# A change to a kernel

A Trainium2 kernel in Tile. Each change is traced through the code before it is run; then its result is given, and at the end why.

## The inputs

From the reference program:

~~~python
kernel_name = 'mk_decoder_preln_d2_seqx_r4_bdb4b0'
~~~

The reference program's inputs, by name, type and shape:

~~~text
x: float32 [32, 128, 256]
ctx_1024: float32 [32, 128, 256]
L0_attn_Wq: float32 [256, 256]
L0_attn_bq: float32 [256]
L0_attn_Wk: float32 [256, 256]
L0_attn_bk: float32 [256]
L0_attn_Wv: float32 [256, 256]
L0_attn_bv: float32 [256]
L0_xattn_W_Q: float32 [16, 256, 16]
L0_xattn_W_K: float32 [16, 256, 16]
L0_xattn_W_V: float32 [16, 256, 16]
L0_xattn_g_w: float32 [256, 256]
L0_xattn_g_b: float32 [256]
L0_xattn_out_w: float32 [256, 256]
L0_xattn_out_b: float32 [256]
L0_ffn_Wg: float32 [256, 8]
L0_ffn_W1: float32 [8, 256, 512]
L0_ffn_W2: float32 [8, 256, 512]
L0_ffn_W3: float32 [8, 512, 256]
L1_attn_omega_proj_w: float32 [2016, 256]
L1_attn_omega_proj_b: float32 [2016]
L1_attn_omega_out_w: float32 [256, 64]
L1_attn_omega_out_b: float32 [256]
L1_attn_vq_proj_in_w: float32 [64, 256]
L1_attn_vq_proj_in_b: float32 [64]
L1_attn_vq_proj_out_w: float32 [256, 64]
L1_attn_vq_proj_out_b: float32 [256]
L1_attn_codebook: float32 [64, 64]
L1_attn_omega_mix: float32 []
L1_attn_vq_mix: float32 []
L1_attn_norm_w: float32 [256]
L1_xattn_Wq: float32 [256, 256]
L1_xattn_bq: float32 [256]
L1_xattn_Wk: float32 [256, 16]
L1_xattn_bk: float32 [16]
L1_xattn_Wv: float32 [256, 16]
L1_xattn_bv: float32 [16]
L1_ffn_routing_W: float32 [8, 256]
L1_ffn_expert_bias: float32 [8]
L1_ffn_sW1: float32 [256, 128]
L1_ffn_sb1: float32 [128]
L1_ffn_sW2: float32 [128, 256]
L1_ffn_sb2: float32 [256]
L1_ffn_rW1: float32 [8, 256, 128]
L1_ffn_rb1: float32 [8, 128]
L1_ffn_rW2: float32 [8, 128, 256]
L1_ffn_rb2: float32 [8, 256]
~~~

## The kernel

This version passes the check below. Parts that the changes do not touch are left out, as marked.

~~~python
from contextlib import ExitStack
import concourse.bass as bass
from concourse import mybir
from concourse._compat import with_exitstack
from concourse.masks import make_identity
F32 = mybir.dt.float32
I32 = mybir.dt.int32
AF = mybir.ActivationFunctionType
ALU = mybir.AluOpType
AX = mybir.AxisListType
P = 128
B = 32
D = 256
NC = D // P
GB = 4
NG = B // GB
GT = GB * P
H = 16
HD = 16
E = 8
FF0 = 512
NF0 = FF0 // P
OM = 64
NBLK = 2 * B + E - 1
# ... lines 25 to 30 stand in the diff
NORM_EPS = 1e-12
ROWS = dict(
    A_bq=(0, 256), E_bv=(256, 16), F_eb=(272, 8), F_sb2=(280, 256), D_vib=(536, 64), D_vob=(600, 256),
)
N_ROWS1, N_ROWS = 272, 856
COLS = dict(A_bk=(0, 2), A_bv=(2, 2), E_bk=(4, 1), F_rb1=(5, 8), F_sb1=(13, 1), E_bq=(14, 4),
# ... lines 37 to 39 left out
N_WB = 1424
class K:
    def __init__(self, ctx, tc, ins, out):
        self.ctx, self.tc, self.nc, self.ins, self.out = ctx, tc, tc.nc, ins, out
        nc = self.nc
        self.const = const = ctx.enter_context(tc.tile_pool(name="const", bufs=1))
        self.ps = ctx.enter_context(
            tc.tile_pool(name="ps", bufs=4, space=bass.MemoryType.PSUM)
        )
        self.lnp = ctx.enter_context(tc.tile_pool(name="ln", bufs=2))
        self.n = 0
        self.x = [const.tile([P, GB, D], F32, name=f"x{g}", tag=f"x{g}") for g in range(NG)]
        self.load_x(0)
        self.rows = self.load("rows", [1, N_ROWS1])
        self.cols = self.load("cols", [P, N_COLS])
        self.ident = const.tile([P, P], F32, name="ident", tag="ident")
        make_identity(nc, self.ident)
        self.ones = const.tile([1, P], F32, name="ones", tag="ones")
        nc.vector.memset(self.ones, 1.0)
        self.mhalf = const.tile([P, GB * H], F32, name="mhalf", tag="mhalf")
        nc.vector.memset(self.mhalf, -0.5)
        self.half = const.tile([P, GB * E], F32, name="half", tag="half")
        nc.vector.memset(self.half, 0.5)
        self.kp = [
            const.tile([P, GT], F32, name=f"kp{g}", tag=f"kp{g}") for g in range(NG)
        ]
        self.vp = [
            const.tile([P, GB, 2 * HD], F32, name=f"vp{g}", tag=f"vp{g}") for g in range(NG)
        ]
        for t in self.vp:
            nc.gpsimd.memset(t[:, :, HD:], 0.0)
            nc.gpsimd.memset(t[:, :, HD : HD + 1], 1.0)
    def load(self, name, shape):
        t = self.const.tile(shape, F32, name=f"w_{name}", tag=f"w_{name}")
        self.nc.sync.dma_start(out=t, in_=self.ins[name])
        return t
    def load_x(self, g):
        src = self.ins["x"].rearrange("b p d -> p b d")
# ... lines 78 to 81 left out
        self.wg0 = self.load("wg0", [P, NC, E])
        self.tri = self.load("tri", [P, E, E])
    def load_late(self):
        self.const = self.ctx.enter_context(self.tc.tile_pool(name="late", bufs=1))
        self.rows2 = self.load("rows2", [1, N_ROWS - N_ROWS1])
        self.wE = self.load("wE", [P, NC, 2 * D])
        self.wr1 = self.load("wr1", [P, NC, E])
        self.rw1 = self.load("rw1", [P, E, NC, P])
        self.rw2 = self.load("rw2", [P, E, D])
        self.sw1 = self.load("sw1", [P, NC, P])
        self.sw2 = self.load("sw2", [P, D])
        self.rb2 = self.load("rb2", [E, D])
    def row(self, name):
        o, n = ROWS[name]
        if o < N_ROWS1:
            return self.rows[0:1, o : o + n]
# ... lines 98 to 101 left out
    def wb(self, name, c):
        o, n = WB[name]
        return self.wB[:, c, o : o + n]
    def bank(self, shape, tag="m"):
        self.n += 1
        return self.ps.tile(shape, F32, name=f"ps{self.n}", tag=tag)
    def rsqrt(self, out, in_, n):
        self.nc.gpsimd.tensor_tensor(out, in_, self.mhalf[: in_.shape[0], 0:n], ALU.pow)
    def bias_mm(self, out, name, m=P, stop=True):
        self.nc.tensor.matmul(out, lhsT=self.ones[0:1, 0:m], rhs=self.row(name), start=False, stop=stop)
    def project(self, out, xT, w, i, bias=None):
        for c in range(NC):
            self.nc.tensor.matmul(
                out, lhsT=xT[:, c, i * P : (i + 1) * P], rhs=w(c),
                start=c == 0, stop=c == NC - 1 and bias is None,
# ... lines 117 to 130 stand in the diff
        nc.vector.tensor_scalar_add(ve, mv[:, :, 1], LN_EPS)
# ... lines 132 to 138 stand in the diff
        nc = self.nc
        for c in range(NC):
            pt = self.bank([P, GB, P])
            for i in range(GB):
                nc.tensor.transpose(pt[:, i, :], h[:, i, c * P : (c + 1) * P], self.ident)
            to = out[:, c, :].rearrange("p (i t) -> p i t", i=GB)
            if c == 0:
                nc.scalar.copy(to, pt)
            else:
                nc.vector.tensor_copy(to, pt)
        return out
    def ranks(self, pool, v):
        nc = self.nc
        by_e = v.unsqueeze(3).to_broadcast([P, GB, E, E])
        by_j = v.unsqueeze(2).to_broadcast([P, GB, E, E])
        gt = pool.tile([P, GB, E, E], F32, name="rk_gt")
        eq = pool.tile([P, GB, E, E], F32, name="rk_eq")
        rank = pool.tile([P, GB, E], F32, name="rk")
        nc.vector.tensor_tensor(gt, by_j, by_e, ALU.is_gt)
        nc.vector.tensor_tensor(eq, by_j, by_e, ALU.is_equal)
        nc.vector.tensor_mul(eq, eq, self.tri.unsqueeze(1).to_broadcast([P, GB, E, E]))
# ... lines 160 to 166 stand in the diff
        tc.tile_pool(name="a2", bufs=2) as p2,
    ):
# ... lines 169 to 174 stand in the diff
            soft = {}
            for what, w0 in (("k", D), ("v", 2 * D)):
                e = p2.tile([P, NC, GB, P], F32, name=f"a_e{what}")
                rs = p2.tile([P, NC, GB], F32, name=f"a_rs{what}")
                mx = p2.tile([P, NC, GB], F32, name=f"a_mx{what}")
                sm = p2.tile([P, NC, GB], F32, name=f"a_sm{what}")
                for f in range(NC):
                    pk = k.bank([P, GB, P], "s")
                    for c in range(NC):
                        nc.tensor.matmul(
                            pk, lhsT=wA[:, c, w0 + f * P : w0 + (f + 1) * P], rhs=hT[:, c, :],
                            start=c == 0, stop=c == NC - 1,
                        )
                    nc.vector.tensor_scalar_add(e[:, f], pk, k.col(f"A_b{what}", f))
                    nc.vector.tensor_reduce(mx[:, f, :], e[:, f], AX.X, ALU.max, negate=True)
                    for i in range(GB):
                        nc.scalar.activation(
                            e[:, f, i, :], e[:, f, i, :], AF.Exp, bias=mx[:, f, i : i + 1],
                            accum_out=sm[:, f, i : i + 1],
                        )
                nc.vector.reciprocal(rs, sm)
                soft[what] = e, rs
# ... lines 197 to 216 left out
            for c in range(NC):
# ... lines 218 to 223 left out
                nc.gpsimd.tensor_tensor(
                    ev[:, c], ev[:, c], rv[:, c, :].unsqueeze(2).to_broadcast([P, GB, P]), ALU.mult
# ... lines 226 to 242 left out
            at = p2.tile([P, GB, P], F32, name="a_at")
            nc.scalar.copy(at, pa)
            for i2 in range(GB // 2):
                po = k.bank([P, 2, D])
                for u in range(2):
                    i = 2 * i2 + u
                    nc.tensor.matmul(po[:, u, :], lhsT=at[:, i, :], rhs=v[:, i, :], start=True, stop=True)
                for u in range(2):
                    i = 2 * i2 + u
                    nc.vector.scalar_tensor_tensor(
# ... lines 253 to 274 stand in the diff
        wv = k.wB[:, :, WB["v"][0] : WB["v"][0] + D].rearrange("p c (h d) -> p c h d", d=HD)
        mu = p1.tile([P, NC, H], F32, name="b_mu")
        for c in range(NC):
            nc.vector.tensor_reduce(mu[:, c], wv[:, c], AX.X, ALU.add)
        nc.vector.tensor_scalar_mul(mu, mu, 1.0 / HD)
        for c in range(NC):
            nc.vector.tensor_sub(wv[:, c], wv[:, c], mu[:, c].unsqueeze(2).to_broadcast([P, H, HD]))
        vals = []
        for i in range(3):
            t = p1.tile([P, 2, PR, 2, HD], F32, name=f"b_v{i}")
            nc.gpsimd.memset(t, 0.0)
            vals.append(t)
        class Group:
            def __init__(self, g):
                self.g = g
                self.c = p2.tile([P, GB, D], F32, name="b_c")
                nc.sync.dma_start(out=self.c, in_=src[:, g * GB : (g + 1) * GB, :])
                self.h = k.layernorm(g)
                self.cT = p2.tile([P, NC, GT], F32, name="b_cT")
                self.hT = p2.tile([P, NC, GT], F32, name="b_hT")
                self.gate = p2.tile([P, NC, GB, P], F32, name="b_gate")
            def turn(self):
                k.transposed(self.cT, self.c)
                k.transposed(self.hT, self.h)
            def keys(self):
                pk = k.bank([P, GT])
# ... lines 301 to 313 left out
        class Seq:
            def __init__(self, group, i):
                self.group, self.g, self.i = group, group.g, i
                self.v = vals[(group.g * GB + i) % 3]
            def project(self):
                i = self.i
                pqk = k.bank([P, 2 * D])
                k.project(pqk[:, 0:D], self.group.hT, lambda c: k.wb("q", c), i)
                k.project(pqk[:, D : 2 * D], self.group.cT, lambda c: k.wb("k", c), i)
                pv = k.bank([P, D + HD])
                for c in range(NC):
                    nc.tensor.matmul(
                        pv, lhsT=self.group.cT[:, c, i * P : (i + 1) * P], rhs=k.wb("v", c),
                        start=c == 0, stop=False,
                    )
                k.bias_mm(pv[:, D : D + HD], "E_bv")
                ra = p2.tile([P, 2 * D], F32, name="b_ra")
                rb = p2.tile([P, 2 * D], F32, name="b_rb")
                nc.vector.tensor_mul(ra, pqk, cos)
                pairs = pqk.rearrange("p (m two) -> p m two", two=2)
                rb2 = rb.rearrange("p (m two) -> p m two", two=2)
                for u in range(2):
                    nc.vector.tensor_mul(rb2[:, :, u], pairs[:, :, 1 - u], sin2[:, :, u])
                self.qk = p2.tile([P, 2 * D], F32, name="b_qk")
                nc.gpsimd.tensor_tensor(self.qk, ra, rb, ALU.add)
                pairs = pv[:, 0:D].rearrange("p (m s d) -> p m s d", s=2, d=HD)
                for s in range(2):
                    nc.scalar.copy(self.v[:, s, :, s, :], pairs[:, :, s, :])
                nc.scalar.copy(k.vp[self.g][:, i, 0:HD], pv[:, D : D + HD])
            def turn(self):
                pt = k.bank([P, 2, NC, P])
                for s in range(2):
                    for c in range(NC):
                        o = s * D + c * P
                        nc.tensor.transpose(pt[:, s, c, :], self.qk[:, o : o + P], k.ident)
                self.qT = p2.tile([P, NC, P], F32, name="b_qT")
                nc.scalar.copy(self.qT, pt[:, 0])
                self.kT = p2.tile([P, NC, 2, P], F32, name="b_kT")
                for s in range(2):
                    nc.scalar.activation(
                        self.kT[:, :, s, :], pt[:, 1], AF.Copy, scale=k.col("parity", s)
                    )
            def scores(self):
                ps = [k.bank([P, NC, 2, P], "s") for _ in range(4)]
                for c in range(NC):
                    for s in range(2):
                        for r in range(4):
                            rows = slice(32 * r, 32 * r + 32)
# ... lines 362 to 383 left out
            def norm(self):
# ... lines 385 to 392 left out
                nc.vector.tensor_reduce(var, sq, AX.X, ALU.add)
                nc.vector.tensor_scalar(var, var, 1.0 / HD, GN_EPS, ALU.mult, ALU.add)
                rs = p2.tile([P, H], F32, name="b_rs")
                k.rsqrt(rs, var, H)
                nc.gpsimd.tensor_tensor(
                    self.ret, self.ret, rs.unsqueeze(2).to_broadcast([P, H, HD]), ALU.mult
                )
                xs = k.x[self.g][:, self.i, :]
                nc.gpsimd.tensor_tensor(xs, xs, ob, ALU.add)
            def gated(self):
# ... lines 403 to 407 left out
                nc.vector.tensor_mul(self.oT, pt, self.group.gate[:, :, self.i, :])
            def out(self):
# ... lines 410 to 413 left out
                    )
                xs = k.x[self.g][:, self.i, :]
                nc.vector.tensor_add(xs, po, xs)
        with tc.manual_schedule(engines={mybir.EngineType.PE}):
            groups = {0: Group(0)}
            groups[0].turn()
# ... lines 420 to 426 stand in the diff
                        seqs[b] = Seq(groups[b // GB], b % GB)
                    getattr(seqs[b], name)()
            step("project", 0)
# ... lines 430 to 436 stand in the diff
                    groups[g + 1] = Group(g + 1)
                    groups[g + 1].turn()
                step("project", b + 2)
                step("turn", b + 1)
                step("values", b)
                if ahead and i > 0:
                    new = groups[g + 1]
                    (new.keys, lambda: new.gates(0), lambda: new.gates(1))[i - 1]()
                step("scores", b + 1)
# ... lines 446 to 609 stand in the diff
                    nc.tensor.transpose(pt[:, c, :], self.xb[:, c * P : (c + 1) * P], k.ident)
                self.xT = p3.tile([P, NC, P], F32, name="c_xT")
                nc.scalar.copy(self.xT, pt)
            def up(self, u):
                pu = k.bank([P, FF0], "s")
                for c in range(NC):
                    nc.tensor.matmul(
                        pu, lhsT=self.xT[:, c, :], rhs=weights(self.j, (2 * c + u) * FF0, FF0),
                        start=c == 0, stop=c == NC - 1,
                    )
                if u == 0:
                    self.su = p3.tile([P, FF0], F32, name="c_su", bufs=2)
                    nc.scalar.activation(self.su, pu, AF.Silu)
                else:
                    nc.vector.tensor_mul(self.su, pu, self.su)
            def turn_hidden(self):
# ... lines 626 to 628 left out
                self.hid = p3.tile([P, NF0, P], F32, name="c_hid", bufs=2)
                nc.vector.tensor_copy(self.hid, ph)
            def down(self):
                py = k.bank([P, D])
                for f in range(NF0):
                    nc.tensor.matmul(
                        py, lhsT=self.hid[:, f, :], rhs=weights(self.j, 2 * NC * FF0 + f * D, D),
                        start=f == 0, stop=f == NF0 - 1,
# ... lines 637 to 653 stand in the diff
                if far:
                    far.turn()
# ... lines 656 to 671 stand in the diff
    NE = OM * OM
    with (
        tc.tile_pool(name="d1", bufs=1) as p1,
        ExitStack() as late,
    ):
        names = dict(vin=[P, NC, OM], vout=[OM, D], code=[OM, OM], wout=[OM, D], mix=[P, 2], normw=[P, D],
                     ob=[OM, D], oba=[OM, 2, OM], iota=[B, OM])
        w = {}
        for name, shape in names.items():
            w[name] = p1.tile(shape, F32, name=f"d_{name}")
            nc.scalar.dma_start(out=w[name], in_=k.ins[name])
# ... lines 683 to 687 left out
        ys = []
        with tc.tile_pool(name="dw", bufs=1) as pw:
            wu = pw.tile([P, NC, OM, OM], F32, name="d_wu")
            for c in range(NC):
                nc.sync.dma_start(out=wu[:, c], in_=k.ins["wu"][:, c])
            phm = k.bank([P, NC, B])
            for g in range(NG):
                y = k.layernorm(g, p1, f"d_y{g}")
                ys.append(y)
# ... lines 697 to 725 left out
        p2 = late.enter_context(tc.tile_pool(name="d2", bufs=2))
        G = p1.tile([OM, B, OM], F32, name="d_G")
        NB = 8
        for b8 in range(B // NB):
            bs = slice(b8 * NB, (b8 + 1) * NB)
            pa = k.bank([OM, NB, OM])
            for b in range(NB):
                ob = om[:, b8 * NB + b, :]
# ... lines 734 to 736 left out
            pc = k.bank([OM, NB, OM])
# ... lines 738 to 791 left out
        add = p1.tile([OM, D], F32, name="d_add")
        nc.vector.memset(add, 0.0)
        nc.vector.tensor_scalar_mul(w["ob"], w["ob"], w["mix"][0:OM, 0:1])
# ... lines 795 to 798 left out
        for g in range(NG):
# ... lines 800 to 816 left out
            rs = p2.tile([P, GB], F32, name="d_rs")
            for i2 in range(GB // 2):
                pl = k.bank([P, 2, D], "s")
# ... lines 820 to 836 left out
def stage_e(k):
    nc, tc = k.nc, k.tc
    J = R = 4
    with (
        tc.tile_pool(name="e1", bufs=1) as p1,
        tc.tile_pool(name="e2", bufs=2) as p2,
    ):
# ... lines 844 to 849 left out
            def __init__(self, g):
                self.g = g
                self.h = k.layernorm(g)
                self.hT = p2.tile([P, NC, GT], F32, name="e_hT")
                self.qT = p2.tile([P, J, GB, P], F32, name="e_qT")
            def turn(self):
                k.transposed(self.hT, self.h)
# ... lines 857 to 864 left out
        class Seq:
            def __init__(self, group, i):
                self.group, self.g, self.i = group, group.g, i
                self.keys = k.kp[group.g][:, i * P : (i + 1) * P]
            def largest(self):
                ps = [k.bank([P, J, P], "s") for _ in range(R)]
                for j in range(J):
                    for r in range(R):
                        rows = slice(32 * r, 32 * r + HD)
# ... lines 874 to 888 left out
            def scores(self):
                self.e = p2.tile([P, R, J, P], F32, name="e_e")
                for r in range(R):
                    rows = slice(32 * r, 32 * r + HD + 1)
# ... lines 893 to 895 left out
            def values(self):
                po = k.bank([P, R, J, 32])
                for c in range(4):
                    rows = slice(32 * c, 32 * c + 32)
# ... lines 900 to 905 left out
            def back(self):
# ... lines 907 to 919 left out
                xs = k.x[self.g][:, self.i, :]
                nc.gpsimd.tensor_tensor(xs, xs, t, ALU.add)
        with tc.manual_schedule(engines={mybir.EngineType.PE}):
# ... lines 923 to 926 left out
            seqs = {}
# ... lines 928 to 933 left out
            for b in range(B + 1):
# ... lines 935 to 937 left out
                before, this, nxt = seq(b - 1), seq(b), seq(b + 1)
# ... lines 939 to 954 left out
def stage_f(k):
    nc, tc = k.nc, k.tc
    with (
        tc.tile_pool(name="f1", bufs=1) as p1,
        tc.tile_pool(name="f2", bufs=2) as p2,
        tc.tile_pool(name="f3", bufs=3) as p3,
    ):
        hTs, cfs = [], []
        for g in range(NG):
            h = k.layernorm(g)
            hT = k.transposed(p1.tile([P, NC, GT], F32, name=f"f_hT{g}"), h)
            hTs.append(hT)
            pl = k.bank([P, GB, E])
            for i in range(GB):
                k.project(pl[:, i, :], hT, lambda c: k.wr1[:, c, :], i, "F_eb")
            lg = p2.tile([P, GB, E], F32, name="f_lg")
            nc.vector.tensor_copy(lg, pl)
            ex = p2.tile([P, GB, E], F32, name="f_ex")
# ... lines 973 to 991 left out
            rank = k.ranks(p2, act)
# ... lines 993 to 995 left out
        for g in range(NG):
# ... lines 997 to 1009 left out
            for i2 in range(GB // 2):
# ... lines 1011 to 1018 left out
                xs = k.x[g][:, 2 * i2 : 2 * i2 + 2, :]
                nc.vector.tensor_add(xs, py, xs)
            for e in range(E):
                hid = hidden(lambda c: k.rw1[:, e, c, :], k.col("F_rb1", e))
                for i2 in range(GB // 2):
# ... lines 1024 to 1030 left out
                    for u in range(2):
                        i = 2 * i2 + u
                        xs = k.x[g][:, i, :]
                        nc.vector.scalar_tensor_tensor(
                            xs, py[:, u, :], cfs[g][:, i, e : e + 1], xs, ALU.mult, ALU.add
                        )
            store(k, g)
# ... lines 1038 to 1044 stand in the diff
    for stage in STAGES:
        stage(k)
def constants():
    import numpy as np
    L = P
    base = (np.arange(0, HD, 2) + 0.4 * HD) / (1.4 * HD)
    power = (np.arange(-(L // 2), L - L // 2) / 512.0)[:, None]
    scale = base[None, :] ** power
    half = HD // 2
    ang = np.arange(L)[:, None] * (1.0 / 10000.0 ** (np.arange(half) / half))[None, :]
    sin, cos = np.sin(ang), np.cos(ang)
    sign = np.array([-1.0, 1.0])
    trig = np.empty((L, 2, 2, H, half, 2))
    for n, s in enumerate((scale, 1.0 / scale)):
        trig[:, 0, n] = (cos * s)[:, None, :, None]
        trig[:, 1, n] = (sin * s)[:, None, :, None] * sign
    gammas = 1.0 - np.exp(np.linspace(np.log(1.0 / 32.0), np.log(1.0 / 512.0), H))
    dist = np.arange(L)[None, :] - np.arange(L)[:, None]
    decay = np.where(dist >= 0, gammas[:, None, None] ** np.maximum(dist, 0), 0.0)
    decay = decay.reshape(NC, 4, 2, L, L).transpose(3, 1, 0, 2, 4).reshape(L, 4, 4, L)
# ... lines 1065 to 1072 stand in the diff
    import numpy as np
    a = {n: np.asarray(v) for n, v in inputs.items()}
    def chunks(w):
        return w.reshape(NC, P, -1).transpose(1, 0, 2)
    heads = lambda w: w.transpose(1, 0, 2).reshape(D, H * HD)
    rep_w = np.zeros((D, 4, 2 * HD), np.float32)
    rep_w[:, :, :HD] = a["L1_xattn_Wk"][:, None, :]
    rep_b = np.zeros((4, 2 * HD), np.float32)
    rep_b[:, :HD] = a["L1_xattn_bk"]
    rep_b[:, HD] = 1.0
    def spread(w):
        out = np.zeros(w.shape[:-1] + (H, 2 * HD), np.float32)
        out[..., :HD] = w.reshape(w.shape[:-1] + (H, HD))
        return out.reshape(w.shape[:-1] + (2 * D,))
    up_r, up_c = np.triu_indices(OM, k=1)
    wu = np.zeros((D, OM, OM), np.float32)
    wu[:, up_r, up_c] = a["L1_attn_omega_proj_w"].T
    bu = np.zeros((OM, OM), np.float32)
    bu[up_r, up_c] = a["L1_attn_omega_proj_b"]
    rows = np.concatenate([
# ... lines 1093 to 1095 left out
    cols = np.concatenate([
        a["L0_attn_bk"].reshape(NC, P).T, a["L0_attn_bv"].reshape(NC, P).T, rep_b.reshape(P, 1),
        a["L1_ffn_rb1"].T, a["L1_ffn_sb1"].reshape(P, 1), spread(a["L1_xattn_bq"]).reshape(4, P).T,
        a["L0_xattn_g_b"].reshape(NC, P).T, (np.arange(P)[:, None] // HD % 2 == np.arange(2)).astype(np.float32),
    ], axis=1)
    w12 = np.stack([a["L0_ffn_W1"], a["L0_ffn_W2"]], axis=1)
    out = dict(
        x=a["x"], ctx=a["ctx_1024"], rows=rows[:, :N_ROWS1], rows2=rows[:, N_ROWS1:], cols=cols,
        wA=chunks(np.concatenate([a["L0_attn_Wq"].T, a["L0_attn_Wk"].T, a["L0_attn_Wv"].T], axis=1)),
        wB=chunks(np.concatenate([
            heads(a["L0_xattn_W_Q"]), heads(a["L0_xattn_W_K"]), heads(a["L0_xattn_W_V"]), a["L1_xattn_Wv"],
            rep_w.reshape(D, P), a["L0_xattn_g_w"].T, a["L0_xattn_out_w"].T,
        ], axis=1)),
        outb=np.broadcast_to(a["L0_xattn_out_b"], (P, D)),
        wg0=chunks(a["L0_ffn_Wg"]),
        wx=np.concatenate([
            w12.reshape(E, 2, NC, P, FF0).transpose(0, 3, 2, 1, 4).reshape(E, P, -1),
            a["L0_ffn_W3"].reshape(E, NF0, P, D).transpose(0, 2, 1, 3).reshape(E, P, -1),
        ], axis=2),
# ... lines 1115 to 1118 left out
        ob=np.broadcast_to(a["L1_attn_omega_out_b"], (OM, D)),
# ... lines 1120 to 1145 left out
~~~

## The check

Each version is built for the chip and then run in the instruction-level simulator with its race detector on. The run must end, and the outputs must be finite and agree with the reference within bounds. A version can fail by a data race, a semaphore race, a deadlock, NaN or inf, wrong values, a read of memory that it has not written, or a refusal by the build. The simulator fills memory that was never written with NaN and refuses most reads of bytes that still belong to an earlier tile. Tile gives a tile its slot at its first write; tiles of one tag take their slots in the order in which the code first writes them, while other ready work may be reordered; a deadlock over slots is found when the kernel is built.

## Change 1, to the kernel above

~~~diff
--- before.py
+++ after.py
@@ -25,6 +25,7 @@
 NX = 2 * NC * FF0 + NF0 * D
 NREG = 12
 REGION = (B + 1) * P
+W = D + 2
 LN_EPS = 1e-5
 GN_EPS = 1e-5
 RMS_EPS = 1e-6
@@ -117,14 +118,14 @@
             )
         if bias is not None:
             self.bias_mm(out, bias)
-    def layernorm(self, g, pool=None, name="h"):
+    def layernorm(self, g, pool=None, name="h", width=D):
         nc = self.nc
         x = self.x[g]
         st = self.lnp.tile([P, GB, 6], F32, name="ln_st")
         mv = self.lnp.tile([P, GB, 2], F32, name="ln_mv")
         ve = self.lnp.tile([P, GB], F32, name="ln_ve")
         rs = self.lnp.tile([P, GB], F32, name="ln_rs")
-        h = (pool or self.lnp).tile([P, GB, D], F32, name=name)
+        h = (pool or self.lnp).tile([P, GB, width], F32, name=name)
         for i in range(GB):
             nc.vector.bn_stats(st[:, i, :], x[:, i, :])
             nc.vector.bn_aggr(mv[:, i, :], st[:, i, :])
@@ -132,7 +133,7 @@
         self.rsqrt(rs, ve, GB)
         for i in range(GB):
             nc.vector.tensor_scalar(
-                h[:, i, :], x[:, i, :], mv[:, i, 0:1], rs[:, i : i + 1], ALU.subtract, ALU.mult
+                h[:, i, 0:D], x[:, i, :], mv[:, i, 0:1], rs[:, i : i + 1], ALU.subtract, ALU.mult
             )
         return h
     def transposed(self, out, h):
@@ -160,7 +161,187 @@
         nc.vector.tensor_add(gt, gt, eq)
         nc.vector.tensor_reduce(rank, gt, AX.X, ALU.add)
         return rank
-def stage_a(k):
+class Dispatch:
+    def __init__(self, k, name, p1, p2, pd):
+        nc = k.nc
+        self.k, self.nc, self.name, self.p1, self.p2 = k, nc, name, p1, p2
+        self.tri = self.tile([P, P], "tri")
+        nc.sync.dma_start(out=self.tri, in_=k.ins["before"])
+        consts = self.tile([P, E + NBLK + 2 * B + 3], "consts")
+        nc.sync.dma_start(out=consts, in_=k.ins["cconst"])
+        o = [0, E, E + NBLK, E + NBLK + B, E + NBLK + B + 1, E + NBLK + 2 * B + 1, E + NBLK + 2 * B + 3]
+        self.region, self.blocks, self.starts, self.part, self.tok, self.dump = (
+            consts[:, a:b] for a, b in zip(o, o[1:])
+        )
+        self.ones = self.tile([P, P], "ones")
+        nc.vector.memset(self.ones, 1.0)
+        self.cum = self.tile([P, B + 1, E], "cum")
+        nc.vector.memset(self.cum[:, 0, :], 0.0)
+        self.zero = self.tile([P, W], "zero")
+        nc.vector.memset(self.zero, 0.0)
+        nc.vector.tensor_copy(self.zero[:, D:], self.dump)
+        self.spare = self.tile([P, NBLK], "spare")
+        nc.vector.tensor_scalar(self.spare, self.blocks, float(P), self.part, ALU.mult, ALU.add)
+        self.wt = [self.tile([P, B], f"wt{n}") for n in range(2)]
+        self.xs = pd.tile([E * REGION, W], F32, name=f"{name}_xs", tag=f"{name}_xs")
+        self.ys = pd.tile([(NBLK + 2 * B) * P, D], F32, name=f"{name}_ys", tag=f"{name}_ys")
+    def tile(self, shape, name, dtype=F32):
+        return self.p1.tile(shape, dtype, name=f"{self.name}_{name}", tag=f"{self.name}_{name}")
+    def work(self, shape, name, dtype=F32):
+        return self.p2.tile(shape, dtype, name=f"{self.name}_{name}", tag=f"{self.name}_{name}")
+    def choose(self, g, rank, v, h):
+        nc = self.nc
+        self.sel, top = [], []
+        m = self.work([P, GB, E], "m")
+        for n in range(2):
+            s = self.work([P, GB, E], f"sel{n}")
+            nc.vector.tensor_single_scalar(s, rank, float(n), ALU.is_equal)
+            nc.vector.tensor_mul(m, s, v)
+            t = self.work([P, GB], f"top{n}")
+            nc.vector.tensor_reduce(t, m, AX.X, ALU.add)
+            self.sel.append(s)
+            top.append(t)
+        nc.vector.tensor_mul(m, self.sel[0], self.blocks[:, 0:E].unsqueeze(1).to_broadcast([P, GB, E]))
+        nc.vector.tensor_reduce(h[:, :, D], m, AX.X, ALU.add)
+        nc.vector.tensor_copy(h[:, :, D + 1], self.tok[:, g * GB : (g + 1) * GB])
+        self.both = self.work([P, GB, E], "both")
+        nc.vector.tensor_add(self.both, self.sel[0], self.sel[1])
+        for i in range(GB):
+            b = g * GB + i
+            nc.vector.tensor_add(self.cum[:, b + 1, :], self.cum[:, b, :], self.both[:, i, :])
+        return top
+    def scatter(self, table, key, src, rows):
+        inst = self.nc.gpsimd.indirect_dma_start(
+            out=table, out_offset=bass.IndirectOffsetOnAxis(ap=rows, axis=0), in_=src, in_offset=None,
+        ).ins
+        key = f"{self.name}_{key}"
+        self.k.tc.declare_no_dep(inst, group=key, reason="every row that is read is written once")
+        self.k.tc.add_to_no_dep_group(key, inst)
+    def place(self, g, h):
+        nc = self.nc
+        pp = self.k.bank([P, GB, E])
+        nc.tensor.matmul(pp, lhsT=self.tri, rhs=self.both, start=True, stop=False)
+        nc.tensor.matmul(pp, lhsT=self.ones, rhs=self.cum[:, g * GB : (g + 1) * GB, :], start=False, stop=True)
+        at = self.work([P, GB, E], "at")
+        nc.vector.tensor_add(at, pp, self.region.unsqueeze(1).to_broadcast([P, GB, E]))
+        m = self.work([P, GB, E], "m")
+        for n in range(2):
+            nc.vector.tensor_mul(m, self.sel[n], at)
+            row = self.work([P, GB], f"row{n}")
+            nc.vector.tensor_reduce(row, m, AX.X, ALU.add)
+            rowi = self.work([P, GB], f"rowi{n}", I32)
+            nc.vector.tensor_copy(rowi, row)
+            for i in range(GB):
+                self.scatter(self.xs, "xs", h[:, i, :], rowi[:, i : i + 1])
+    def finish(self):
+        nc = self.nc
+        pn = self.k.bank([P, E])
+        nc.tensor.matmul(pn, lhsT=self.ones, rhs=self.cum[:, B, :], start=True, stop=True)
+        count = self.tile([P, E], "count")
+        nc.vector.tensor_copy(count, pn)
+        fill = self.tile([P, E], "fill")
+        nc.vector.tensor_add(fill, count, self.region)
+        filli = self.tile([P, E], "filli", I32)
+        nc.vector.tensor_scalar_add(filli, fill, self.part)
+        for e in range(E):
+            self.scatter(self.xs, "xs", self.zero, filli[:, e : e + 1])
+        need = self.tile([P, E, B], "need")
+        nc.vector.tensor_tensor(
+            need, count.unsqueeze(2).to_broadcast([P, E, B]),
+            self.starts.unsqueeze(1).to_broadcast([P, E, B]), ALU.is_gt,
+        )
+        nb = self.tile([P, E], "nb")
+        nc.vector.tensor_reduce(nb, need, AX.X, ALU.add)
+        end = self.tile([P, E], "end")
+        nc.vector.tensor_copy(end[:, 0:1], nb[:, 0:1])
+        for e in range(1, E):
+            nc.vector.tensor_add(end[:, e : e + 1], end[:, e - 1 : e], nb[:, e : e + 1])
+        M = E - 1
+        over = lambda v: v.unsqueeze(1).to_broadcast([P, NBLK, M])
+        done = self.tile([P, NBLK, M], "done")
+        nc.vector.tensor_tensor(
+            done, over(end[:, 0:M]), self.blocks.unsqueeze(2).to_broadcast([P, NBLK, M]), ALU.is_le
+        )
+        self.be = be = self.tile([P, NBLK], "be")
+        nc.vector.tensor_reduce(be, done, AX.X, ALU.add)
+        self.bei = self.tile([P, NBLK], "bei", I32)
+        nc.vector.tensor_copy(self.bei, be)
+        picked = self.tile([P, NBLK, M], "picked")
+        nc.vector.tensor_mul(picked, done, over(nb[:, 0:M]))
+        br = self.tile([P, NBLK], "br")
+        nc.vector.tensor_reduce(br, picked, AX.X, ALU.add)
+        nc.vector.tensor_sub(br, self.blocks, br)
+        step = self.tile([P, M], "step")
+        nc.vector.tensor_sub(step, count[:, 1:E], count[:, 0:M])
+        nc.vector.tensor_mul(done, done, over(step))
+        bc = self.tile([P, NBLK], "bc")
+        nc.vector.tensor_reduce(bc, done, AX.X, ALU.add)
+        nc.vector.tensor_scalar_add(bc, bc, count[:, 0:1])
+        nc.vector.scalar_tensor_tensor(br, br, float(P), bc, ALU.mult, ALU.min)
+        self.bri = self.tile([P, NBLK], "bri", I32)
+        nc.vector.scalar_tensor_tensor(self.bri, be, float(REGION), br, ALU.mult, ALU.add)
+        self.regs = {}
+    def load_regs(self, b0):
+        why = "counts of tokens, held to the table's range by min and max on the chip"
+        n = min(NREG, NBLK - b0)
+        load = self.nc.values_load_multi_w_load_instructions
+        _, es = load(
+            self.bei[0:1, b0 : b0 + n], engines=[mybir.EngineType.PE], min_val=0, max_val=E - 1,
+            skip_runtime_bounds_check_because=why,
+        )
+        _, rs = load(
+            self.bri[0:1, b0 : b0 + n], engines=[mybir.EngineType.SP], min_val=0, max_val=E * REGION - P,
+            skip_runtime_bounds_check_because=why,
+        )
+        for j in range(n):
+            self.regs[b0 + j] = es[j], rs[j]
+    def read(self, j, xb):
+        if j % NREG == 0:
+            self.load_regs(j)
+        self.nc.sync.dma_start(out=xb, in_=self.xs[bass.ds(self.regs[j][1], P), :])
+    def send(self, j, xb, yb):
+        at = self.work([P, 1], "to")
+        self.nc.vector.scalar_tensor_tensor(
+            at, xb[:, D : D + 1], self.be[:, j : j + 1], xb[:, D + 1 :], ALU.not_equal, ALU.add
+        )
+        to = self.work([P, 1], "toi", I32)
+        self.nc.vector.tensor_max(to, at, self.spare[:, j : j + 1])
+        self.scatter(self.ys, "ys", yb, to)
+    def collect(self, g, yg):
+        n = GB * 2 * P
+        src = self.ys[NBLK * P + g * n : NBLK * P + (g + 1) * n, :].rearrange("(i p n) d -> p i n d", p=P, n=2)
+        self.nc.sync.dma_start(out=yg, in_=src)
+        for i in range(GB):
+            x = self.k.x[g][:, i, :]
+            for n in range(2):
+                w = self.wt[n][:, g * GB + i : g * GB + i + 1]
+                self.nc.vector.scalar_tensor_tensor(x, yg[:, i, n, :], w, x, ALU.mult, ALU.add)
+class RouteC:
+    def __init__(self, k, g, pool):
+        self.k, self.g, self.pool = k, g, pool
+        self.h = k.layernorm(g, pool, "c_h", W)
+        self.hT = pool.tile([P, NC, GT], F32, name="c_hT")
+    def turn(self):
+        self.k.transposed(self.hT, self.h)
+    def choose(self):
+        k, nc, g, d = self.k, self.k.nc, self.g, self.k.disp
+        gs = slice(g * GB, (g + 1) * GB)
+        pl = k.bank([P, GB, E])
+        for i in range(GB):
+            k.project(pl[:, i, :], self.hT, lambda c: k.wg0[:, c, :], i)
+        lg = self.pool.tile([P, GB, E], F32, name="c_lg")
+        nc.vector.tensor_copy(lg, pl)
+        top = d.choose(g, k.ranks(self.pool, lg), lg, self.h)
+        ex = self.pool.tile([P, GB], F32, name="c_ex")
+        nc.vector.tensor_sub(ex, top[1], top[0])
+        nc.scalar.activation(ex, ex, AF.Exp)
+        p = self.pool.tile([P, GB], F32, name="c_p")
+        nc.vector.tensor_scalar_add(p, ex, 1.0)
+        nc.vector.reciprocal(d.wt[0][:, gs], p)
+        nc.vector.tensor_mul(d.wt[1][:, gs], ex, d.wt[0][:, gs])
+    def place(self):
+        self.k.disp.place(self.g, self.h)
+def stage_a(k, later):
     nc, tc = k.nc, k.tc
     with (
         tc.tile_pool(name="a1", bufs=1) as p1,
@@ -169,6 +350,7 @@
         wA = p1.tile([P, NC, 3 * D], F32, name="a_w")
         nc.scalar.dma_start(out=wA, in_=k.ins["wA"])
         k.load_rest()
+        later()
         for g in range(NG):
             h = k.layernorm(g)
             hT = k.transposed(p2.tile([P, NC, GT], F32, name="a_hT"), h)
@@ -253,22 +435,23 @@
                         k.x[g][:, i, :], po[:, u, :], rq[:, i : i + 1], k.x[g][:, i, :],
                         ALU.mult, ALU.add,
                     )
-def stage_b(k):
+def load_b(k, p1):
+    for name, key, shape in (
+        ("wB", "wB", [P, NC, N_WB]), ("trig", "trig", [P, 2, 2 * D]), ("decay", "decay", [P, 4, 4, P]),
+        ("ob", "outb", [P, D]),
+    ):
+        t = p1.tile(shape, F32, name=f"b_{name}")
+        k.nc.sync.dma_start(out=t, in_=k.ins[key])
+        setattr(k, name, t)
+def stage_b(k, p1):
     nc, tc = k.nc, k.tc
     PR = H // 2
     with (
-        tc.tile_pool(name="b1", bufs=1) as p1,
         tc.tile_pool(name="b2", bufs=2) as p2,
         tc.tile_pool(name="b3", bufs=3) as p3,
+        tc.tile_pool(name="c2", bufs=1) as pc,
     ):
-        k.wB = p1.tile([P, NC, N_WB], F32, name="b_w")
-        nc.sync.dma_start(out=k.wB, in_=k.ins["wB"])
-        trig = p1.tile([P, 2, 2 * D], F32, name="b_trig")
-        nc.sync.dma_start(out=trig, in_=k.ins["trig"])
-        decay = p1.tile([P, 4, 4, P], F32, name="b_decay")
-        nc.sync.dma_start(out=decay, in_=k.ins["decay"])
-        ob = p1.tile([P, D], F32, name="b_ob")
-        nc.sync.dma_start(out=ob, in_=k.ins["outb"])
+        trig, decay, ob = k.trig, k.decay, k.ob
         cos, sin = trig[:, 0, :], trig[:, 1, :]
         sin2 = sin.rearrange("p (m two) -> p m two", two=2)
         src = k.ins["ctx"].rearrange("b p d -> p b d")
@@ -420,7 +603,7 @@
             groups[0].keys()
             for f in range(NC):
                 groups[0].gates(f)
-            seqs = {}
+            seqs, routes = {}, {}
             def step(name, b):
                 if 0 <= b < B:
                     if b not in seqs:
@@ -430,7 +613,7 @@
             step("turn", 0)
             step("project", 1)
             step("scores", 0)
-            for b in range(B + 3):
+            for b in range(B + 8):
                 g, i = divmod(b, GB)
                 ahead = g + 1 < NG
                 if i == 0 and ahead:
@@ -446,164 +629,31 @@
                 step("norm", b)
                 step("gated", b - 2)
                 step("out", b - 3)
+                lag, new = divmod(b - 7, GB)
+                if new == 0 and 0 <= lag < NG:
+                    routes[lag] = RouteC(k, lag, pc)
+                for n, what in ((1, "turn"), (2, "choose"), (4, "place")):
+                    lag, rest = divmod(b - 7 - n, GB)
+                    if rest == 0 and 0 <= lag < NG:
+                        getattr(routes[lag], what)()
 def stage_c(k):
     nc, tc = k.nc, k.tc
     with (
         tc.tile_pool(name="c1", bufs=1) as p1,
-        tc.tile_pool(name="c2", bufs=2) as p2,
         tc.tile_pool(name="c3", bufs=3) as p3,
-        tc.tile_pool(name="cd", bufs=1, space=bass.MemoryType.DRAM) as pd,
     ):
-        tri = p1.tile([P, P], F32, name="c_tri")
-        nc.sync.dma_start(out=tri, in_=k.ins["before"])
-        ones = p1.tile([P, P], F32, name="c_ones")
-        nc.vector.memset(ones, 1.0)
-        consts = p1.tile([P, E + NBLK + B + 1], F32, name="c_consts")
-        nc.sync.dma_start(out=consts, in_=k.ins["cconst"])
         wx = p1.tile([P, E, NX], F32, name="c_wx")
         for e in range(E):
             nc.sync.dma_start(out=wx[:, e, :], in_=k.ins["wx"][e])
-        region, blocks, last = consts[:, 0:E], consts[:, E : E + NBLK], consts[:, E + NBLK :]
-        xs = pd.tile([E * REGION, D], F32, name="c_xs")
-        ys = pd.tile([NBLK * P, D], F32, name="c_ys")
-        def scatter(src, rows):
-            inst = nc.gpsimd.indirect_dma_start(
-                out=xs, out_offset=bass.IndirectOffsetOnAxis(ap=rows, axis=0), in_=src, in_offset=None,
-            ).ins
-            tc.declare_no_dep(inst, group="c_xs", reason="every row of the table is written once")
-            tc.add_to_no_dep_group("c_xs", inst)
-        zero = p1.tile([P, D], F32, name="c_zero")
-        cum = p1.tile([P, B + 1, E], F32, name="c_cum")
-        nc.vector.memset(cum[:, 0, :], 0.0)
-        sel = [p1.tile([P, B, E], F32, name=f"c_sel{n}") for n in range(2)]
-        pos = [p1.tile([P, B], F32, name=f"c_pos{n}") for n in range(2)]
-        wt = [p1.tile([P, B], F32, name=f"c_wt{n}") for n in range(2)]
-        for g in range(NG):
-            gs = slice(g * GB, (g + 1) * GB)
-            h = k.layernorm(g)
-            hT = k.transposed(p2.tile([P, NC, GT], F32, name="c_hT"), h)
-            pl = k.bank([P, GB, E])
-            for i in range(GB):
-                k.project(pl[:, i, :], hT, lambda c: k.wg0[:, c, :], i)
-            lg = p2.tile([P, GB, E], F32, name="c_lg")
-            nc.vector.tensor_copy(lg, pl)
-            rank = k.ranks(p2, lg)
-            top = []
-            for n in range(2):
-                nc.vector.tensor_single_scalar(sel[n][:, gs, :], rank, float(n), ALU.is_equal)
-                m = p2.tile([P, GB, E], F32, name=f"c_m{n}")
-                nc.vector.tensor_mul(m, sel[n][:, gs, :], lg)
-                t = p2.tile([P, GB], F32, name=f"c_top{n}")
-                nc.vector.tensor_reduce(t, m, AX.X, ALU.add)
-                top.append(t)
-            ex = p2.tile([P, GB], F32, name="c_ex")
-            nc.vector.tensor_sub(ex, top[1], top[0])
-            nc.scalar.activation(ex, ex, AF.Exp)
-            p = p2.tile([P, GB], F32, name="c_p")
-            nc.vector.tensor_scalar_add(p, ex, 1.0)
-            nc.vector.reciprocal(wt[0][:, gs], p)
-            nc.vector.tensor_mul(wt[1][:, gs], ex, wt[0][:, gs])
-            both = p2.tile([P, GB, E], F32, name="c_both")
-            nc.vector.tensor_add(both, sel[0][:, gs, :], sel[1][:, gs, :])
-            for i in range(GB):
-                b = g * GB + i
-                nc.vector.tensor_add(cum[:, b + 1, :], cum[:, b, :], both[:, i, :])
-            pp = k.bank([P, GB, E])
-            nc.tensor.matmul(pp, lhsT=tri, rhs=both, start=True, stop=False)
-            nc.tensor.matmul(pp, lhsT=ones, rhs=cum[:, gs, :], start=False, stop=True)
-            at = p2.tile([P, GB, E], F32, name="c_at")
-            nc.vector.tensor_add(at, pp, region.unsqueeze(1).to_broadcast([P, GB, E]))
-            for n in range(2):
-                m = p2.tile([P, GB, E], F32, name=f"c_m{n}")
-                nc.vector.tensor_mul(m, sel[n][:, gs, :], at)
-                nc.vector.tensor_reduce(pos[n][:, gs], m, AX.X, ALU.add)
-                row = p2.tile([P, GB], I32, name=f"c_row{n}")
-                nc.vector.tensor_copy(row, pos[n][:, gs])
-                for i in range(GB):
-                    scatter(h[:, i, :], row[:, i : i + 1])
-        pn = k.bank([P, E])
-        nc.tensor.matmul(pn, lhsT=ones, rhs=cum[:, B, :], start=True, stop=True)
-        need = p1.tile([P, E, B], F32, name="c_need")
-        nc.vector.tensor_tensor(
-            need, pn.unsqueeze(2).to_broadcast([P, E, B]),
-            last[:, 0:B].unsqueeze(1).to_broadcast([P, E, B]), ALU.is_gt,
-        )
-        nb = p1.tile([P, E], F32, name="c_nb")
-        nc.vector.tensor_reduce(nb, need, AX.X, ALU.add)
-        end = p1.tile([P, E], F32, name="c_end")
-        nc.vector.tensor_copy(end[:, 0:1], nb[:, 0:1])
-        for e in range(1, E):
-            nc.vector.tensor_add(end[:, e : e + 1], end[:, e - 1 : e], nb[:, e : e + 1])
-        count = p1.tile([P, E], F32, name="c_count")
-        nc.vector.tensor_copy(count, pn)
-        nc.vector.memset(zero, 0.0)
-        fill = p1.tile([P, E], F32, name="c_fill")
-        nc.vector.tensor_add(fill, count, region)
-        nc.vector.tensor_scalar_add(fill, fill, last[:, B : B + 1])
-        filli = p1.tile([P, E], I32, name="c_filli")
-        nc.vector.tensor_copy(filli, fill)
-        for e in range(E):
-            scatter(zero, filli[:, e : e + 1])
-        M = E - 1
-        done = p1.tile([P, NBLK, M], F32, name="c_done")
-        nc.vector.tensor_tensor(
-            done, end[:, 0:M].unsqueeze(1).to_broadcast([P, NBLK, M]),
-            blocks.unsqueeze(2).to_broadcast([P, NBLK, M]), ALU.is_le,
-        )
-        be = p1.tile([P, NBLK], F32, name="c_be")
-        nc.vector.tensor_reduce(be, done, AX.X, ALU.add)
-        picked = p1.tile([P, NBLK, M], F32, name="c_picked")
-        nc.vector.tensor_mul(picked, done, nb[:, 0:M].unsqueeze(1).to_broadcast([P, NBLK, M]))
-        br = p1.tile([P, NBLK], F32, name="c_br")
-        nc.vector.tensor_reduce(br, picked, AX.X, ALU.add)
-        nc.vector.tensor_sub(br, blocks, br)
-        step = p1.tile([P, M], F32, name="c_step")
-        nc.vector.tensor_sub(step, count[:, 1:E], count[:, 0:M])
-        nc.vector.tensor_mul(done, done, step.unsqueeze(1).to_broadcast([P, NBLK, M]))
-        bc = p1.tile([P, NBLK], F32, name="c_bc")
-        nc.vector.tensor_reduce(bc, done, AX.X, ALU.add)
-        nc.vector.tensor_scalar_add(bc, bc, count[:, 0:1])
-        nc.vector.scalar_tensor_tensor(br, br, float(P), bc, ALU.mult, ALU.min)
-        nc.vector.scalar_tensor_tensor(br, be, float(REGION), br, ALU.mult, ALU.add)
-        bei = p1.tile([P, NBLK], I32, name="c_bei")
-        nc.vector.tensor_copy(bei, be)
-        bri = p1.tile([P, NBLK], I32, name="c_bri")
-        nc.vector.tensor_copy(bri, br)
-        off = p1.tile([P, E], F32, name="c_off")
-        nc.vector.tensor_sub(off, end, nb)
-        nc.vector.scalar_tensor_tensor(off, off, float(P), region, ALU.mult, ALU.subtract)
-        back = []
-        for n in range(2):
-            nc.vector.tensor_mul(sel[n], sel[n], off.unsqueeze(1).to_broadcast([P, B, E]))
-            t = p1.tile([P, B], F32, name=f"c_t{n}")
-            nc.vector.tensor_reduce(t, sel[n], AX.X, ALU.add)
-            nc.vector.tensor_add(t, t, pos[n])
-            i32 = p1.tile([P, B], I32, name=f"c_back{n}")
-            nc.vector.tensor_copy(i32, t)
-            back.append(i32)
-        why = "counts of tokens, held to the table's range by min and max on the chip"
-        regs = {}
-        def load_regs(b0):
-            n = min(NREG, NBLK - b0)
-            _, es = nc.values_load_multi_w_load_instructions(
-                bei[0:1, b0 : b0 + n], engines=[mybir.EngineType.PE], min_val=0, max_val=E - 1,
-                skip_runtime_bounds_check_because=why,
-            )
-            _, rs = nc.values_load_multi_w_load_instructions(
-                bri[0:1, b0 : b0 + n], engines=[mybir.EngineType.SP], min_val=0, max_val=E * REGION - P,
-                skip_runtime_bounds_check_because=why,
-            )
-            for j in range(n):
-                regs[b0 + j] = es[j], rs[j]
+        d = k.disp
+        d.finish()
         def weights(j, o, n):
-            return wx[:, bass.ds(regs[j][0], 1), o : o + n].rearrange("p n f -> p (n f)")
+            return wx[:, bass.ds(d.regs[j][0], 1), o : o + n].rearrange("p n f -> p (n f)")
         class Block:
             def __init__(self, j):
                 self.j = j
-                if j % NREG == 0:
-                    load_regs(j)
-                self.xb = p3.tile([P, D], F32, name="c_xb", bufs=4)
-                nc.sync.dma_start(out=self.xb, in_=xs[bass.ds(regs[j][1], P), :])
+                self.xb = p3.tile([P, W], F32, name="c_xb", bufs=6)
+                d.read(j, self.xb)
             def turn(self):
                 pt = k.bank([P, NC, P])
                 for c in range(NC):
@@ -637,17 +687,17 @@
                     )
                 yb = p3.tile([P, D], F32, name="c_yb")
                 nc.scalar.copy(yb, py)
-                nc.sync.dma_start(out=ys[self.j * P : (self.j + 1) * P, :], in_=yb)
+                d.send(self.j, self.xb, yb)
         with tc.manual_schedule(engines={mybir.EngineType.PE, mybir.EngineType.SP}):
-            blocks_ = {j: Block(j) for j in range(3)}
+            live = {j: Block(j) for j in range(3)}
             for j in range(2):
-                blocks_[j].turn()
+                live[j].turn()
             for u in range(2):
-                blocks_[0].up(u)
+                live[0].up(u)
             for j in range(NBLK):
-                this, nxt, far = (blocks_.get(j + n) for n in range(3))
+                this, nxt, far = (live.get(j + n) for n in range(3))
                 if j + 3 < NBLK:
-                    blocks_[j + 3] = Block(j + 3)
+                    live[j + 3] = Block(j + 3)
                 if nxt:
                     nxt.up(0)
                 this.turn_hidden()
@@ -656,16 +706,10 @@
                 if nxt:
                     nxt.up(1)
                 this.down()
-                del blocks_[j]
-        for b in range(B):
-            for n in range(2):
-                yg = p3.tile([P, D], F32, name=f"c_yg{n}", tag=("c_xb", "c_yb")[n], bufs=(4, 3)[n])
-                nc.gpsimd.indirect_dma_start(
-                    out=yg, out_offset=None,
-                    in_=ys, in_offset=bass.IndirectOffsetOnAxis(ap=back[n][:, b : b + 1], axis=0),
-                )
-                x = k.x[b // GB][:, b % GB, :]
-                nc.vector.scalar_tensor_tensor(x, yg, wt[n][:, b : b + 1], x, ALU.mult, ALU.add)
+                del live[j]
+    with tc.tile_pool(name="cy", bufs=2) as p2:
+        for g in range(NG):
+            d.collect(g, p2.tile([P, GB, 2, D], F32, name="c_yg"))
 def stage_d(k):
     nc, tc = k.nc, k.tc
     k.load_late()
@@ -1038,7 +1082,21 @@
 def store(k, g):
     to = k.out.rearrange("b p d -> p b d")
     k.nc.sync.dma_start(out=to[:, g * GB : (g + 1) * GB, :], in_=k.x[g])
-STAGES = (stage_a, stage_b, stage_c, stage_d, stage_e, stage_f)
+def stages_abc(k):
+    tc = k.tc
+    with (
+        tc.tile_pool(name="r1", bufs=1) as p1,
+        tc.tile_pool(name="r2", bufs=2) as p2,
+        tc.tile_pool(name="rd", bufs=1, space=bass.MemoryType.DRAM) as pd,
+    ):
+        with tc.tile_pool(name="b1", bufs=1) as pb:
+            def later():
+                load_b(k, pb)
+                k.disp = Dispatch(k, "r", p1, p2, pd)
+            stage_a(k, later)
+            stage_b(k, pb)
+        stage_c(k)
+STAGES = (stages_abc, stage_d, stage_e, stage_f)
 @with_exitstack
 def kernel_body(ctx: ExitStack, tc, ins, out):
     k = K(ctx, tc, ins, out)
@@ -1065,8 +1123,12 @@
     tri = np.broadcast_to(np.tri(E, k=-1), (P, E, E))
     iota = np.broadcast_to(np.arange(OM), (B, OM))
     before = np.triu(np.ones((P, P)), k=1)
+    part = np.arange(P)[:, None]
     cconst = np.concatenate([np.arange(E) * REGION, np.arange(NBLK), np.arange(B) * P])
-    cconst = np.concatenate([np.broadcast_to(cconst, (P, cconst.size)), np.arange(P)[:, None]], axis=1)
+    cconst = np.concatenate([
+        np.broadcast_to(cconst, (P, cconst.size)), part, NBLK * P + 2 * (np.arange(B) * P + part),
+        np.full((P, 2), -1.0),
+    ], axis=1)
     out = dict(before=before, cconst=cconst, trig=trig.reshape(L, 2, 2 * D), decay=decay, tri=tri, iota=iota)
     return {n: np.ascontiguousarray(a, np.float32) for n, a in out.items()}
 def layout(inputs):
~~~

### Trace

1. The hunks in order.
- `W = D + 2` = 258.
- `layernorm` takes `width`; `h` is `[P, GB, width]`, written at `0:D`.
- `Dispatch`: constants in `r1`, work tags in `r2` (bufs 2), DRAM `xs` `[33792, 258]` and `ys` `[(71+64)*128, 256]`, no-dep groups `r_xs`, `r_ys`.
- `RouteC`: tags `c_h`, `c_hT`, `c_lg`, `rk*` in `c2`, PSUM tag `m`.
- `later()` is called inside `stage_a`.
- `load_b` fills `b1`, now opened before stage A; `c2` has bufs 1.
- Stage B loop runs to `B + 8` and carries the route steps.
- `stage_c` keeps `wx`; `c_xb` is `[P, W]` with bufs 6; `send` scatters; `collect` uses pool `cy`.
- `stages_abc` nests the pools; `cconst` gains token rows and two columns of -1.

2. Constants. REGION = 33·128 = 4224, NBLK = 71. `cconst` has 8 + 71 + 32 + 1 + 32 + 2 = 146 columns; `E + NBLK + 2 * B + 3` = 146. Cuts `o` = 0, 8, 79, 111, 112, 144, 146 give region, blocks, starts, part, tok, dump, matching the host order.

3. Is x finished before a route normalises it? Group g's last sequence is 4g+3, and `step("out", b - 3)` writes it at b = 4g+6. `RouteC` is made at b = 4g+7. Later writes to `k.x[g]` come only in `collect`. For g = 7: made at 35, turn 36, choose 37, place 39; `range(40)` ends at 39. All eight groups are placed.

4. Can `c_h` with one slot deadlock? At b = 11 the text makes `RouteC(1)` first, then calls `place` of route 0, which reads the old `h` in its scatters. The new `h` is first written by `tensor_scalar(h[:, i, 0:D], ...)` on VectorE and needs the slot those scatters release. The scatters need `rowi`, from VectorE, written later in the text. The manual schedule names only `EngineType.PE`, so VectorE work may be reordered. What `place(0)` needs besides the old `h` and the constants: bank `pp`, `at`, `m`, `row`, `rowi`, `sel`, `both`, `cum`. None is an `ln_*` or `c2` tile. `m` takes its second slot after `choose(0)`'s, and `choose(1)` comes at b = 13. On PE, the `pp` matmuls at b = 11 precede `turn(1)` at b = 12, the first PE reader of the new `h`. The PSUM tag `m` tiles ahead of `pp` belong to steps that never read `c_h`. The `ln_rs` slot held by route 1 is wanted again two layernorms later, at b = 15, after the scatters. No cycle forms.

5. Does `place(g)` use its own `sel` and `both`? `choose(g)` is at 4g+9, `place(g)` at 4g+11, `choose(g+1)` at 4g+13. The attributes still hold group g's tiles. `cum[:, g*GB:(g+1)*GB]` was written by the memset (row 0) and by `choose` up to g.

6. Who writes `h[:, :, D:]`? `tensor_reduce(h[:, :, D], ...)` stores the first expert, using `blocks[:, 0:E]` = 0..7; `tensor_copy(h[:, :, D + 1], tok)` stores 9088 + 2t. Both precede `place`, so all 258 columns are written. `transposed` reads columns 0:256 only.

7. Rows of `xs`. Real rows are region + rank, distinct per expert; filler rows are region + count + part, at most 4096 + 127 < 4224. No two scatters of `r_xs` share a row. A block reads 128 rows from min(br·128, count), ending by count + 127, all written. The read in `read` is outside the group. `filli` and `bri` are now converted to I32 by the arithmetic instruction itself; the maxima are 33791 and 7·4224 + 4096 = 33664 = `E * REGION - P`, exact in fp32.

8. Rows of `ys`. For a real row, `at` = (first expert ≠ be) + tok, so 9088 + 2t or 9088 + 2t + 1; the largest is 9088 + 8190 + 1 = 17279 < 17280. `spare` is at most 70·128 + 127 = 9087, so `tensor_max` keeps `at`. A filler row has -1, -1: `at` = 1 - 1 = 0 and `to` = `spare`, distinct per block and partition. Can a spare block resend a real row? For j ≥ end[7], be = 7 and br ≥ nb[7], so br·128 ≥ count and the min starts it at count: filler only. An empty expert has end[e] = end[e-1] and is skipped by `done`. Each token's two rows are written once.

9. `collect`. `n = GB * 2 * P` = 1024 is used for the slice before the inner loop rebinds `n`. Row offset i·256 + 2p + n equals 2·((4g+i)·128 + p) + n − 1024g, agreeing with `tok`. Slot 0 is the first expert, weighted by `wt[0]`. The spare rows below 9088 are never read.

10. `c_xb` lifetime. Block j's tile now lives until `send(j)`. At trip j, blocks j..j+3 are live: four of six slots. With SP and PE in text order, the load for j+3 needs block j−3's slot, released by `send(j-3)`, three trips earlier. At j = 67 block 70 is loaded; j = 70 only drains. `regs` for j = 12 load at trip 9, with few older registers live. The write to `ys` left SP for the GpSimd queue, where indirect DMA belongs; `yb` (3 slots) and `toi` (2 slots) release on its completion.

11. Space, bytes per partition. The Trainium skill, SBUF — State Buffer, gives about 208 KiB usable = 212992. Const: x 32768, kp 16384, vp 4096, rows 1088, ident and ones 1024, mhalf and half 384, wg0, tri, cols about 450: about 56200. `ln`: 8192 + about 400. `r1`: tri 512, consts 584, ones 512, cum 1056, zero 1032, spare 284, wt 256, need 1024, done and picked 3976, be, bei, br, bc, bri 1420, small about 200: about 10900, near 11000 padded. `r2`: under 2000.
Stage C: wx 8·3072·4 = 98304; xb 6·1032 = 6192 (old 4096); xT 3072, su 4096, hid 4096, yb 3072. Total about 197000, some 15 KiB under the limit. The old `c1` held most of `r1`, and the old `c2` is gone. `cy` takes 16384 after `c1` closes.
Stage A: base 78000, `b1` 11392 + 4096 + 8192 + 1024 = 24704 plus `b_mu` and vals 6272 = 30976, wA 6144, printed `a2` tags about 30000; 145000 plus tiles left out.
Stage B: base 78000, `b1` 24704 + vals 6144, `c2` 4128 + 4096 + 2048 + small = 10900, printed `b2` tags 2·(16384 + 6144 + 3072) = 51200; about 171000. The `b3` tiles and some `b2` tiles are left out; 41 KiB remain for them.

12. Operands. `tensor_add(at, pp, region...)` has one PSUM input; `need` now reads SBUF `count`. All inputs start at partition 0. In `send` the output `at` is `[P, 1]` with pointer scalar `be[:, j:j+1]` in fp32. `pp` opens with `start=True` over its whole bank before the second matmul. `self.tri` of `Dispatch` is tagged `r_tri`, apart from `k.tri`. Stage E and D lines do not use `wb`; `b1` already closed after stage B.

13. Weighing. Indices, lifetimes and values close. The riskiest new access is the single-slot `c_h` write placed in the text ahead of `place` of the prior route; it is closed by `tc.manual_schedule(engines={mybir.EngineType.PE})`, which leaves VectorE free, and by PE order putting `pp` before the next `turn`. A build deadlock there ranks first among the remaining risks, stage B space second. The forecast is a pass.

Verdict before the run: it passes the check (chance of passing: 66 in 100).

### Result

The version passed the check. It also gave the right result on a Trainium2 chip.

## Why change 1 passed

A near version failed with a data race:

~~~text
RaceCondition: Single-core race (core 0)
WRITE(r_ys_172) without proper synchronization with prior op WRITE(r_ys_172) that updates DMASW2_49 to 288, but this WRITE only waited on DMASW2_49 >= 272. Both are SDMA packets (numbered per (queue, engine) ring, over the whole run, in the order their producers registered them): prior is packet #138 on SWDGE queue 0 (qPoolDynamic) engine 14; current is packet #139 on SWDGE queue 0 (qPoolDynamic) engine 0: different SDMA engines of one queue, and nothing but a waited semaphore orders packets across engines. Remedy: wait the earlier DMA's semaphore before issuing the later one, or keep every pa [cut]
[cut]
~~~

From that version to this one:

~~~diff
--- before.py
+++ after.py
@@ -181,7 +181,9 @@
         nc.vector.memset(self.zero, 0.0)
         nc.vector.tensor_copy(self.zero[:, D:], self.dump)
+        self.spare = self.tile([P, NBLK], "spare")
+        nc.vector.tensor_scalar(self.spare, self.blocks, float(P), self.part, ALU.mult, ALU.add)
         self.wt = [self.tile([P, B], f"wt{n}") for n in range(2)]
         self.xs = pd.tile([E * REGION, W], F32, name=f"{name}_xs", tag=f"{name}_xs")
-        self.ys = pd.tile([2 * B * P + 2 * P + 2, D], F32, name=f"{name}_ys", tag=f"{name}_ys")
+        self.ys = pd.tile([(NBLK + 2 * B) * P, D], F32, name=f"{name}_ys", tag=f"{name}_ys")
     def tile(self, shape, name, dtype=F32):
         return self.p1.tile(shape, dtype, name=f"{self.name}_{name}", tag=f"{self.name}_{name}")
@@ -299,12 +301,14 @@
         self.nc.sync.dma_start(out=xb, in_=self.xs[bass.ds(self.regs[j][1], P), :])
     def send(self, j, xb, yb):
-        to = self.work([P, 1], "to", I32)
+        at = self.work([P, 1], "to")
         self.nc.vector.scalar_tensor_tensor(
-            to, xb[:, D : D + 1], self.be[:, j : j + 1], xb[:, D + 1 :], ALU.not_equal, ALU.add
+            at, xb[:, D : D + 1], self.be[:, j : j + 1], xb[:, D + 1 :], ALU.not_equal, ALU.add
         )
+        to = self.work([P, 1], "toi", I32)
+        self.nc.vector.tensor_max(to, at, self.spare[:, j : j + 1])
         self.scatter(self.ys, "ys", yb, to)
     def collect(self, g, yg):
         n = GB * 2 * P
-        src = self.ys[g * n : (g + 1) * n, :].rearrange("(i p n) d -> p i n d", p=P, n=2)
+        src = self.ys[NBLK * P + g * n : NBLK * P + (g + 1) * n, :].rearrange("(i p n) d -> p i n d", p=P, n=2)
         self.nc.sync.dma_start(out=yg, in_=src)
         for i in range(GB):
@@ -1123,6 +1127,6 @@
     cconst = np.concatenate([np.arange(E) * REGION, np.arange(NBLK), np.arange(B) * P])
     cconst = np.concatenate([
-        np.broadcast_to(cconst, (P, cconst.size)), part, 2 * (np.arange(B) * P + part),
-        np.full((P, 1), -1.0), 2 * (B * P + part),
+        np.broadcast_to(cconst, (P, cconst.size)), part, NBLK * P + 2 * (np.arange(B) * P + part),
+        np.full((P, 2), -1.0),
     ], axis=1)
     out = dict(before=before, cconst=cconst, trig=trig.reshape(L, 2, 2 * D), decay=decay, tri=tri, iota=iota)
~~~

The weak place is `scatter(self.ys, "ys", yb, to)`. `declare_no_dep` removes the waits between the scatters of group `r_ys`, so the code must give every scatter its own rows. The Trainium skill, DMA: Bandwidth & Descriptors, states the rule: nothing orders DMAs across the 16 engines except a wait on the completion semaphore. The message agrees.

Token rows are unique: 9088 + 2t or 9088 + 2t + 1. A filler row carries -1, -1, so `at` = 1 − 1 = 0, and `tensor_max(to, at, self.spare[:, j : j + 1])` gives 128j + p, at most 9087. That row differs per block and partition and lies below every token row.

The near version had no `spare`. Its filler row carried -1 and `2 * (B * P + part)`, so `to` = 8193 + 2p, with p counted from the expert's first filler row, and the same rows came up again in every block that holds filler. The message shows two writes to `r_ys_172` on engines 14 and 0, with a wait of 272 against 288, one DMA's 16 short. The pair is likely filler rows of two `send` calls; the message names no row. The same `declare_no_dep` lines stand in the passing version, where `spare` makes them safe. `collect` read only rows below 8192 in the near version, so harm on a chip is doubtful (no chip run of it is shown).

The trace in hindsight. Step 8 decided it: filler rows go to `spare`, distinct per block and partition. Step 13 ranked the `c_h` slot riskiest; the only failing run shown points to the `ys` scatter.

Step 4, "belong to steps that never read `c_h`", is false: `RouteC.turn` of route 0 at b = 8 takes two tag `m` banks and reads `c_h`. None of them reads route 1's tile, so the conclusion stands. Step 3, "Later writes to `k.x[g]` come only in `collect`", is too wide: stages D, E and F also write it, but only after every route has read it, so that conclusion stands too. Step 11, "small = 10900": `c2` is 4128 + 4096 + 2048 + 288 = 10560.

The stage A and B sums in step 11 did not count the left-out tiles, and "few older registers live" in step 10 was uncounted. The successful build settles the slot deadlock, space and registers.

To carry over. When indirect scatters are placed in a no-dependency group, compute the destination row of padding entries as well as real ones, and check that no row repeats across the DMAs of the group, even rows that nothing reads.
